# Gated causal cross-attention and quantized SwiGLU feed-forward block with layer norms

A Trainium2 kernel in raw Bass, and a series of changes to it. Each change is traced through the code, then its result is given.

The assertions fix eight batches of 256 rows by 256 columns, and each engine runs its own instruction stream with explicit semaphores. A loop of three trips with two parities pipelines layer norm, score and value matmuls, exponentials and the residual for the batches, while Vector, Scalar and Pool quantize the six gate and up weight slots. Buffers with suffix `p` alternate by batch, unit or chunk parity, and the eight PSUM banks each have a named role (`XT`, `CT`, `U`, `SC`, `VH`, `OUT`, `X2T`, `MISC`) until the feed-forward part reuses them. There, gate and up matmuls fill four banks per half, Silu writes `silu` and a product writes `hid`, and eight chunks are requantized, projected by `down`, scaled by `scale_out`, added to the residual by Pool and stored by the sync queue. Hand-overs, including a write followed by a read on one engine, are ordered by semaphore counts, many of which grow with the batch, unit or chunk index.

## The inputs

The reference program's inputs, by name, type and shape:

~~~text
x: float32 [8, 256, 256]
ctx_1024: float32 [8, 256, 256]
g_xattn: float32 [1]
g_ffn: float32 [1]
L0_xattn_Wq: float32 [256, 256]
L0_xattn_Wk: float32 [256, 256]
L0_xattn_Wv: float32 [256, 256]
L0_ffn_clip_x: float32 [1]
L0_ffn_clip_down: float32 [1]
L0_ffn_w_gate: float32 [704, 256]
L0_ffn_w_up: float32 [704, 256]
L0_ffn_w_down: float32 [256, 704]
~~~

## The kernel

This version passes the check below.

~~~python
from contextlib import ExitStack
import concourse.bass as bass
from concourse import mybir
P = 128
F32 = mybir.dt.float32
BF16 = mybir.dt.bfloat16
I16 = mybir.dt.int16
ALU = mybir.AluOpType
ACT = mybir.ActivationFunctionType
AX = mybir.AxisListType
QMAX = 127.0
LN_EPS = 1e-5
MASKED = -1e30
def at_least(engine, sem, value):
    if not isinstance(value, int) or value > 0:
        engine.wait_ge(sem, value)
def wait_alone(engine, sem, value, met):
    if not isinstance(value, int):
        engine.wait_ge(*met)
    engine.wait_ge(sem, value)
def gated_block(nc, x, ctx_in, g_xattn, g_ffn, Wq, Wk, Wv, clip_x, clip_down, w_gate, w_up, w_down, out):
    B, S, D = x.shape
    I = w_gate.shape[0]
    KT = D // P
    QT = S // P
    NT = B * QT
    HALF = B * S // 2
    CH = 512
    FULL = I // P
    REST = I - FULL * P
    SLOTS = FULL + 1
    assert S == 256 and D == 256 and REST == P // 2 and B % 2 == 0 and HALF == 2 * CH
    SCORE_SCALE = float(D) ** -0.5
    x_tiles = x.rearrange("b (t p) d -> p (b t) d", p=P)
    ctx_tiles = ctx_in.rearrange("b (t p) d -> p (b t) d", p=P)
    out_tiles = out.rearrange("b (t p) d -> p (b t) d", p=P).rearrange("p (s c) d -> p s c d", s=2)
    with ExitStack() as stack:
        def sb(name, shape, dt=F32):
            return stack.enter_context(nc.sbuf_tensor(name, shape, dt))
        def sem(name):
            return stack.enter_context(nc.semaphore(name))
        xs = sb("xs", [P, NT, D])
        ctx_nat = [sb(f"ctx_nat{p}", [P, QT, D]) for p in range(2)]
        wq_sb = sb("wq_sb", [P, KT, D])
        wk_sb = sb("wk_sb", [P, KT, D])
        wv_sb = sb("wv_sb", [P, KT, D])
        wgu = sb("wgu", [P, SLOTS, 2, D])
        wd = sb("wd", [P, KT, SLOTS * P])
        scalars = sb("scalars", [P, 4])
        tanh_g = sb("tanh_g", [P, 2])
        exp_clip = sb("exp_clip", [P, 2])
        one_exp = sb("one_exp", [P, 2])
        sig_clip = sb("sig_clip", [P, 2])
        clip_scale = sb("clip_scale", [P, 2])
        ident = sb("ident", [P, P])
        ident_bf = sb("ident_bf", [P, P], BF16)
        causal = sb("causal", [P, P], BF16)
        ones = sb("ones", [P, P])
        minus_half = sb("minus_half", [P, QT])
        a_sb = sb("a_sb", [P, KT, D])
        wvT = sb("wvT", [P, KT, D])
        bn1 = sb("bn1", [P, QT, 6])
        bn2 = sb("bn2", [P, QT, 6])
        mv1 = [sb(f"mv1_{p}", [P, QT, 2]) for p in range(2)]
        mv2 = [sb(f"mv2_{p}", [P, QT, 2]) for p in range(2)]
        var1 = [sb(f"var1_{p}", [P, QT]) for p in range(2)]
        var2 = [sb(f"var2_{p}", [P, QT]) for p in range(2)]
        rstd1 = [sb(f"rstd1_{p}", [P, QT]) for p in range(2)]
        rstd2 = [sb(f"rstd2_{p}", [P, QT]) for p in range(2)]
        xn = [sb(f"xn{p}", [P, QT, D]) for p in range(2)]
        xnT = [sb(f"xnT{p}", [P, KT, S]) for p in range(2)]
        ctxT = [sb(f"ctxT{p}", [P, KT, S]) for p in range(2)]
        uT = [sb(f"uT{p}", [P, KT, S]) for p in range(2)]
        neg_max = [sb(f"neg_max{p}", [P, QT]) for p in range(2)]
        row_sum = [sb(f"row_sum{p}", [P, QT]) for p in range(2)]
        inv_sum = [sb(f"inv_sum{p}", [P, QT]) for p in range(2)]
        probs0 = [sb(f"probs0_{p}", [P, S]) for p in range(2)]
        probs1 = [sb(f"probs1_{p}", [P, P]) for p in range(2)]
        vh = [sb(f"vh{p}", [P, QT, D]) for p in range(2)]
        xn2 = [sb(f"xn2_{p}", [P, QT, D]) for p in range(2)]
        xn2T = sb("xn2T", [P, KT, B * S])
        xmax = sb("xmax", [P, B])
        wmax = sb("wmax", [P, SLOTS, 2])
        wscale = sb("wscale", [P, SLOTS, 2])
        winv = sb("winv", [P, SLOTS, 2])
        wgu_i16 = sb("wgu_i16", [P, 2, 2, D], I16)
        wgu_q = sb("wgu_q", [P, SLOTS, 2, D], BF16)
        wdmax = sb("wdmax", [P, KT])
        wdscale = sb("wdscale", [P, KT])
        wdinv = sb("wdinv", [P, KT])
        wd_i16 = sb("wd_i16", [P, KT, SLOTS * P], I16)
        wd_q = sb("wd_q", [P, KT, SLOTS * P], BF16)
        wguT = sb("wguT", [P, SLOTS, 2, KT, P], BF16)
        wdT = sb("wdT", [P, SLOTS, D], BF16)
        wd_diag = sb("wd_diag", [P, KT, P])
        wd_row = sb("wd_row", [P, D])
        col_max = sb("col_max", [P, 2])
        one_max = sb("one_max", [1, 2])
        act_scale = sb("act_scale", [P, 2])
        act_inv = sb("act_inv", [P, 2])
        gu_scale = sb("gu_scale", [P, SLOTS, 2])
        xq_i16 = sb("xq_i16", [P, KT, B * S], I16)
        xq = sb("xq", [P, KT, B * S], BF16)
        silu = [sb(f"silu{p}", [P, HALF]) for p in range(2)]
        unit_scale = [sb(f"unit_scale{p}", [P, 1]) for p in range(2)]
        hid = sb("hid", [P, 2 * FULL + 1, HALF])
        hmax = sb("hmax", [P, 2 * FULL + 1])
        out_scale = sb("out_scale", [P, D])
        hq_i16 = [sb(f"hq_i16_{p}", [P, 2 * FULL + 1, P], I16) for p in range(2)]
        hq = [sb(f"hq{p}", [P, 2 * FULL + 1, P], BF16) for p in range(2)]
        ffn = [sb(f"ffn{p}", [P, 2, D]) for p in range(2)]
        res = [sb(f"res{p}", [P, 2, D]) for p in range(2)]
        ps = stack.enter_context(nc.psum_tensor("ps", [P, 8, CH], F32))
        XT, CT, U, SC, VH, OUT, X2T, MISC = range(8)
        def bank(n):
            return ps[:, n, :]
        def bank2(n):
            return ps[:, n, :].rearrange("p (t d) -> p t d", t=2)
        qkv_in = sem("qkv_in")
        scalars_in = sem("scalars_in")
        x_in = [sem(f"x_in{p}") for p in range(2)]
        c_in = [sem(f"c_in{p}") for p in range(2)]
        wgu_in = sem("wgu_in")
        wd_in = sem("wd_in")
        zeroed = sem("zeroed")
        consts = sem("consts")
        tanh_done = sem("tanh_done")
        exp_clip_done = sem("exp_clip_done")
        clip_step = sem("clip_step")
        wv_tr = sem("wv_tr")
        a_mm = sem("a_mm")
        wvT_ready = sem("wvT_ready")
        a_ready = sem("a_ready")
        bn1_done = sem("bn1_done")
        mv1_done = sem("mv1_done")
        var1_done = sem("var1_done")
        rstd1_done = sem("rstd1_done")
        xn_ready = sem("xn_ready")
        tr_done = sem("tr_done")
        xnT_ready = sem("xnT_ready")
        ctxT_ready = sem("ctxT_ready")
        u_done = sem("u_done")
        uT_ready = sem("uT_ready")
        scores_done = sem("scores_done")
        max_done = sem("max_done")
        exp_done = sem("exp_done")
        inv_sum_done = sem("inv_sum_done")
        vh_done = sem("vh_done")
        vh_ready = sem("vh_ready")
        attn_done = sem("attn_done")
        x1_done = sem("x1_done")
        bn2_done = sem("bn2_done")
        mv2_done = sem("mv2_done")
        var2_done = sem("var2_done")
        rstd2_done = sem("rstd2_done")
        xn2_ready = sem("xn2_ready")
        tr2_done = sem("tr2_done")
        xn2T_ready = sem("xn2T_ready")
        xmax_done = sem("xmax_done")
        wmax_done = sem("wmax_done")
        wscale_done = sem("wscale_done")
        winv_done = sem("winv_done")
        wint_done = sem("wint_done")
        wgu_q_done = [sem(f"wgu_q_done{p}") for p in range(2)]
        wdmax_done = sem("wdmax_done")
        wdscale_done = sem("wdscale_done")
        wdinv_done = sem("wdinv_done")
        wdint_done = sem("wdint_done")
        wd_q_done = sem("wd_q_done")
        wgu_tr = sem("wgu_tr")
        wguT_ready = sem("wguT_ready")
        wd_tr = sem("wd_tr")
        wdT_ready = sem("wdT_ready")
        wd_diag_done = sem("wd_diag_done")
        wd_row_mm = sem("wd_row_mm")
        wd_row_ready = sem("wd_row_ready")
        col_max_done = sem("col_max_done")
        max_turned = sem("max_turned")
        one_max_done = sem("one_max_done")
        max_spread = sem("max_spread")
        act_scale_done = sem("act_scale_done")
        act_inv_done = sem("act_inv_done")
        gu_scale_done = sem("gu_scale_done")
        xq_int_done = [sem(f"xq_int_done{p}") for p in range(2)]
        xq_ready = sem("xq_ready")
        gate_done = sem("gate_done")
        up_done = sem("up_done")
        silu_done = sem("silu_done")
        unit_scale_done = sem("unit_scale_done")
        hid_done = sem("hid_done")
        hmax_done = sem("hmax_done")
        out_scale_done = sem("out_scale_done")
        hq_int_act = sem("hq_int_act")
        hq_int_dve = sem("hq_int_dve")
        hq_ready = sem("hq_ready")
        down_done = sem("down_done")
        ffn_done = sem("ffn_done")
        res_done = sem("res_done")
        stored = [sem(f"stored{p}") for p in range(2)]
        block = stack.enter_context(nc.Block())
        @block.sync
        def _(sp):
            def load_x(b, j, p):
                at_least(sp, x_in[p], 16 * j)
                sp.dma_start(xs[:, bass.ds(QT * b, QT), :], x_tiles[:, bass.ds(QT * b, QT), :]).then_inc(x_in[p], 16)
            def load_ctx(b, j, p):
                at_least(sp, tr_done, b - 1)
                sp.dma_start(ctx_nat[p][:], ctx_tiles[:, bass.ds(QT * b, QT), :]).then_inc(c_in[p], 16)
            load_x(0, 0, 0)
            sp.dma_start(wk_sb[:], Wk.rearrange("(t p) d -> p t d", p=P)).then_inc(qkv_in, 16)
            load_ctx(0, 0, 0)
            load_x(1, 0, 1)
            load_ctx(1, 0, 1)
            for n, w in enumerate((w_gate, w_up)):
                sp.dma_start(wgu[:, 0:FULL, n, :],
                             w[0:FULL * P, :].rearrange("(t p) d -> p t d", p=P)).then_inc(wgu_in, 16)
                for q in range(2):
                    sp.dma_start(wgu[q * REST:(q + 1) * REST, FULL, n, :], w[FULL * P:I, :]).then_inc(wgu_in, 16)
            with sp.Fori(1, B // 2) as j:
                for p in range(2):
                    load_x(2 * j + p, j, p)
                    load_ctx(2 * j + p, j, p)
            wd_rows = w_down.rearrange("(t p) i -> p t i", p=P)
            sp.dma_start(wd[:, :, 0:I], wd_rows).then_inc(wd_in, 16)
            sp.dma_start(wd[:, :, I:SLOTS * P], wd_rows[:, :, FULL * P:I]).then_inc(wd_in, 16)
            def store(c, k, p):
                sp.wait_ge(res_done, c + 1)
                sp.dma_start(out_tiles[:, :, bass.ds(c, 1), :].rearrange("p s c d -> p s (c d)"),
                             res[p][:]).then_inc(stored[p], 16)
            with sp.Fori(0, 4) as k:
                for p in range(2):
                    store(2 * k + p, k, p)
            for p in range(2):
                sp.wait_ge(stored[p], 16 * 4)
        @block.gpsimd
        def _(pool):
            nc.gpsimd.memset(ident[:], 0.0).then_inc(zeroed, 1)
            nc.gpsimd.memset(causal[:], 0.0).then_inc(zeroed, 1)
            nc.gpsimd.memset(minus_half[:], -0.5).then_inc(consts, 1)
            nc.gpsimd.memset(ones[:], 1.0).then_inc(consts, 1)
            pool.wait_ge(zeroed, 2)
            nc.gpsimd.affine_select(out=ident[:], in_=ident[:], compare_op=ALU.not_equal, fill=1.0, base=0,
                                    pattern=[[-1, P]], channel_multiplier=1).then_inc(consts, 1)
            nc.gpsimd.affine_select(out=causal[:], in_=causal[:], compare_op=ALU.is_ge, fill=MASKED, base=0,
                                    pattern=[[1, P]], channel_multiplier=-1).then_inc(consts, 1)
            pool.wait_ge(consts, 4)
            nc.gpsimd.tensor_copy(ident_bf[:], ident[:]).then_inc(consts, 1)
            def rstd(b, p, var_done, var, dst, done):
                pool.wait_ge(var_done, b + 1)
                nc.gpsimd.tensor_tensor(dst[p][:], var[p][:], minus_half[:], ALU.pow).then_inc(done, 1)
            def weight_ints(s, p):
                pool.wait_ge(wint_done, s + 1)
                nc.gpsimd.tensor_copy(wgu_q[:, bass.ds(s, 1), :, :].rearrange("p s n d -> p (s n d)"),
                                      wgu_i16[:, p, :, :].rearrange("p n d -> p (n d)")).then_inc(wgu_q_done[p], 1)
            rstd(0, 0, var1_done, var1, rstd1, rstd1_done)
            rstd(1, 1, var1_done, var1, rstd1, rstd1_done)
            with pool.Fori(0, B // 2 - 1) as j:
                for p in range(2):
                    b = 2 * j + p
                    rstd(b + 2, p, var1_done, var1, rstd1, rstd1_done)
                    rstd(b, p, var2_done, var2, rstd2, rstd2_done)
                    weight_ints(b, p)
            rstd(B - 2, 0, var2_done, var2, rstd2, rstd2_done)
            pool.wait_ge(wdint_done, KT)
            nc.gpsimd.tensor_copy(wd_q[:], wd_i16[:]).then_inc(wd_q_done, 1)
            rstd(B - 1, 1, var2_done, var2, rstd2, rstd2_done)
            def add_residual(c, k, p):
                pool.wait_ge(ffn_done, c + 1)
                at_least(pool, stored[p], 16 * k)
                x1 = xs[:].rearrange("p (s c) d -> p s c d", s=2)[:, :, bass.ds(c, 1), :]
                nc.gpsimd.tensor_tensor(res[p][:], ffn[p][:], x1.rearrange("p s c d -> p s (c d)"),
                                        ALU.add).then_inc(res_done, 1)
            for p in range(2):
                add_residual(p, 0, p)
            with pool.Fori(1, 4) as k:
                for p in range(2):
                    add_residual(2 * k + p, k, p)
        @block.tensor
        def _(pe):
            def transposes(b, j, p):
                pe.wait_ge(xn_ready, b + 1)
                at_least(pe, xnT_ready, b)
                for e in range(KT):
                    for t in range(QT):
                        nc.tensor.transpose(bank2(XT)[:, e, t * P:(t + 1) * P], xn[p][:, t, e * P:(e + 1) * P],
                                            ident[:])
                pe.wait_ge(c_in[p], 16 * (j + 1))
                at_least(pe, ctxT_ready, b)
                for e in range(KT):
                    for t in range(QT):
                        last = nc.tensor.transpose(bank2(CT)[:, e, t * P:(t + 1) * P],
                                                   ctx_nat[p][:, t, e * P:(e + 1) * P], ident[:])
                last.then_inc(tr_done, 1)
            def project_queries(b, p):
                pe.wait_ge(xnT_ready, b + 1)
                at_least(pe, uT_ready, b)
                for f in range(KT):
                    for e in range(KT):
                        last = nc.tensor.matmul(bank2(U)[:, f, :], a_sb[:, e, f * P:(f + 1) * P], xnT[p][:, e, :],
                                                start=(e == 0), stop=(e == KT - 1))
                last.then_inc(u_done, 1)
            def scores(b, p):
                pe.wait_ge(uT_ready, b + 1)
                pe.wait_ge(ctxT_ready, b + 1)
                at_least(pe, exp_done, b)
                for k, (c0, n) in enumerate(((0, S), (S, P))):
                    for f in range(KT):
                        nc.tensor.matmul(bank(SC)[:, c0:c0 + n], ctxT[p][:, f, k * P:(k + 1) * P],
                                         uT[p][:, f, k * P:S], start=(f == 0), stop=False)
                    last = nc.tensor.matmul(bank(SC)[:, c0:c0 + P], ident_bf[:], causal[:], start=False, stop=True)
                last.then_inc(scores_done, 1)
            def values(b, p):
                pe.wait_ge(ctxT_ready, b + 1)
                at_least(pe, vh_ready, b)
                for k in range(QT):
                    for e in range(KT):
                        last = nc.tensor.matmul(bank2(VH)[:, k, :], ctxT[p][:, e, k * P:(k + 1) * P], wvT[:, e, :],
                                                start=(e == 0), stop=(e == KT - 1))
                last.then_inc(vh_done, 1)
            def attend(b, p):
                pe.wait_ge(exp_done, b + 1)
                pe.wait_ge(vh_ready, b + 1)
                at_least(pe, x1_done, b)
                nc.tensor.matmul(bank2(OUT)[:, 0, :], probs0[p][:, 0:P], vh[p][:, 0, :], start=True, stop=True)
                nc.tensor.matmul(bank2(OUT)[:, 1, :], probs0[p][:, P:S], vh[p][:, 0, :], start=True, stop=False)
                nc.tensor.matmul(bank2(OUT)[:, 1, :], probs1[p][:], vh[p][:, 1, :], start=False,
                                 stop=True).then_inc(attn_done, 1)
            def transposes2(b, p):
                pe.wait_ge(xn2_ready, b + 1)
                at_least(pe, xn2T_ready, b)
                for e in range(KT):
                    for t in range(QT):
                        last = nc.tensor.transpose(bank2(X2T)[:, e, t * P:(t + 1) * P],
                                                   xn2[p][:, t, e * P:(e + 1) * P], ident[:])
                last.then_inc(tr2_done, 1)
            pe.wait_ge(consts, 5)
            pe.wait_ge(qkv_in, 16 * 3)
            for h in range(KT):
                for e in range(KT):
                    last = nc.tensor.transpose(bank2(MISC)[:, e, h * P:(h + 1) * P], wv_sb[:, h, e * P:(e + 1) * P],
                                               ident[:])
            last.then_inc(wv_tr, 1)
            for e in range(KT):
                for h in range(KT):
                    last = nc.tensor.matmul(bank2(U)[:, e, :], wq_sb[:, h, e * P:(e + 1) * P], wk_sb[:, h, :],
                                            start=(h == 0), stop=(h == KT - 1))
            last.then_inc(a_mm, 1)
            transposes(0, 0, 0)
            pe.wait_ge(a_ready, 1)
            project_queries(0, 0)
            scores(0, 0)
            transposes(1, 0, 1)
            pe.wait_ge(wvT_ready, 1)
            values(0, 0)
            project_queries(1, 1)
            with pe.Fori(0, B // 2 - 1) as j:
                for p in range(2):
                    b = 2 * j + p
                    attend(b, p)
                    scores(b + 1, 1 - p)
                    transposes(b + 2, j + 1, p)
                    values(b + 1, 1 - p)
                    project_queries(b + 2, p)
                    transposes2(b, p)
            attend(B - 2, 0)
            scores(B - 1, 1)
            values(B - 1, 1)
            for p in range(2):
                pe.wait_ge(wgu_q_done[p], SLOTS // 2)
            pe.wait_ge(uT_ready, B)
            for n, bk in enumerate((XT, CT, U)):
                view = ps[:, bk, :].bitcast(BF16).rearrange("p (s n k i) -> p s n k i", s=2, n=2, k=KT)
                for s in range(2):
                    for g in range(2):
                        for k in range(KT):
                            last = nc.tensor.transpose(view[:, s, g, k, :],
                                                       wgu_q[:, 2 * n + s, g, k * P:(k + 1) * P], ident_bf[:])
                last.then_inc(wgu_tr, 1)
            transposes2(B - 2, 0)
            attend(B - 1, 1)
            pe.wait_ge(wd_q_done, 1)
            for n, bk in enumerate((SC, MISC)):
                view = ps[:, bk, :].bitcast(BF16)[:, 0:3 * D].rearrange("p (s h) -> p s h", s=3)
                for s in range(3):
                    i0 = (3 * n + s) * P
                    for t in range(KT):
                        last = nc.tensor.transpose(view[:, s, t * P:(t + 1) * P], wd_q[:, t, i0:i0 + P], ident_bf[:])
                last.then_inc(wd_tr, 1)
            pe.wait_ge(wd_diag_done, 1)
            nc.tensor.matmul(bank(VH)[:, 0:D], ones[:], wd_diag[:].rearrange("p t i -> p (t i)"), start=True,
                             stop=True).then_inc(wd_row_mm, 1)
            transposes2(B - 1, 1)
            def spread_max(n, bk):
                pe.wait_ge(col_max_done, n + 1)
                nc.tensor.transpose(ps[0:1, bk, 0:P], col_max[:, n:n + 1], ident[:]).then_inc(max_turned, 1)
                pe.wait_ge(one_max_done, n + 1)
                nc.tensor.matmul(ps[:, bk, P:P + 1], ones[0:1, :], one_max[0:1, n:n + 1], start=True,
                                 stop=True).then_inc(max_spread, 1)
            spread_max(0, OUT)
            pe.wait_ge(wguT_ready, 3)
            pe.wait_ge(wd_row_ready, 1)
            pe.wait_ge(act_scale_done, 1)
            pe.wait_ge(wdT_ready, 2)
            pe.wait_ge(xn2T_ready, B)
            def hidden(i, n, half):
                for g, (free, done) in enumerate(((silu_done, gate_done), (hid_done, up_done))):
                    at_least(pe, free, n - 1)
                    for c in range(2):
                        if isinstance(n, int) and g == 0:
                            pe.wait_ge(xq_ready, 2 * half + c + 1)
                        for k in range(KT):
                            col = (2 * half + c) * CH
                            last = nc.tensor.matmul(
                                bank(4 * half + 2 * g + c),
                                wguT[:, bass.ds(i, 1), g, k, :].rearrange("p s i -> p (s i)"),
                                xq[:, k, col:col + CH], start=(k == 0), stop=(k == KT - 1))
                    last.then_inc(done, 1)
            for half in range(2):
                hidden(0, half, half)
            with pe.Fori(1, FULL) as i:
                for half in range(2):
                    hidden(i, 2 * i + half, half)
            for g, (free, done) in enumerate(((silu_done, gate_done), (hid_done, up_done))):
                pe.wait_ge(free, 2 * FULL - 1)
                for c in range(2):
                    for half in range(2):
                        rows = slice(half * REST, (half + 1) * REST)
                        for k in range(KT):
                            col = (2 * half + c) * CH
                            last = nc.tensor.matmul(ps[rows, 2 * g + c, :], wguT[:, FULL, g, k, rows],
                                                    xq[:, k, col:col + CH], start=(k == 0), stop=(k == KT - 1))
                last.then_inc(done, 1)
            pe.wait_ge(hid_done, 2 * FULL)
            spread_max(1, 7)
            def down(c, p):
                pe.wait_ge(hq_ready, c + 1)
                at_least(pe, ffn_done, c - 1)
                for half in range(2):
                    dst = bank(2 * p + half)[:, 0:D]
                    for i in range(FULL):
                        nc.tensor.matmul(dst, hq[p][:, 2 * i + half, :], wdT[:, i, :], start=(i == 0), stop=False)
                    rows = slice(half * REST, (half + 1) * REST)
                    last = nc.tensor.matmul(dst, hq[p][rows, 2 * FULL, :], wdT[rows, FULL, :], start=False, stop=True)
                last.then_inc(down_done, 1)
            for p in range(2):
                down(p, p)
            with pe.Fori(1, 4) as k:
                for p in range(2):
                    down(2 * k + p, p)
        @block.scalar
        def _(act):
            act.dma_start(wq_sb[:], Wq.rearrange("(t p) d -> p t d", p=P)).then_inc(qkv_in, 16)
            act.dma_start(wv_sb[:], Wv.rearrange("(t p) d -> p t d", p=P)).then_inc(qkv_in, 16)
            for n, s in enumerate((g_xattn, g_ffn, clip_x, clip_down)):
                act.dma_start(scalars[:, n:n + 1], s.rearrange("(a b) -> a b", a=1).to_broadcast([P, 1])).then_inc(
                    scalars_in, 16)
            def xnT_out(b, p):
                act.wait_ge(tr_done, b + 1)
                nc.scalar.copy(xnT[p][:], bank2(XT)).then_inc(xnT_ready, 1)
            def ctxT_out(b, p):
                act.wait_ge(tr_done, b + 1)
                nc.scalar.copy(ctxT[p][:], bank2(CT)).then_inc(ctxT_ready, 1)
            def uT_out(b, p):
                act.wait_ge(u_done, b + 1)
                nc.scalar.copy(uT[p][:], bank2(U)).then_inc(uT_ready, 1)
            def exponentials(b, p):
                act.wait_ge(max_done, b + 1)
                nc.scalar.activation(probs0[p][:], bank(SC)[:, 0:S], ACT.Exp, bias=neg_max[p][:, 0:1],
                                     accum_out=row_sum[p][:, 0:1])
                nc.scalar.activation(probs1[p][:], bank(SC)[:, S:S + P], ACT.Exp, bias=neg_max[p][:, 1:2],
                                     accum_out=row_sum[p][:, 1:2]).then_inc(exp_done, 1)
            def values_out(b, p):
                act.wait_ge(vh_done, b + 1)
                act.wait_ge(inv_sum_done, b + 1)
                for k in range(QT):
                    last = nc.scalar.activation(vh[p][:, k, :], bank2(VH)[:, k, :], ACT.Copy,
                                                scale=inv_sum[p][:, k:k + 1])
                last.then_inc(vh_ready, 1)
            def xn2T_out(b, p):
                wait_alone(act, tr2_done, b + 1, (scalars_in, 16))
                nc.scalar.copy(xn2T[:, :, bass.ds(b * S, S)], bank2(X2T)).then_inc(xn2T_ready, 1)
            def weight_ints(s, j, p):
                act.wait_ge(winv_done, s + 1)
                wait_alone(act, wgu_q_done[p], j, (scalars_in, 16))
                for g in range(2):
                    last = nc.scalar.activation(wgu_i16[:, p, g, :],
                                                wgu[:, bass.ds(s, 1), g, :].rearrange("p s d -> p (s d)"), ACT.Copy,
                                                scale=winv[:, bass.ds(s, 1), g])
                last.then_inc(wint_done, 1)
            act.wait_ge(scalars_in, 16 * 4)
            nc.scalar.activation(tanh_g[:], scalars[:, 0:2], ACT.Tanh).then_inc(tanh_done, 1)
            nc.scalar.activation(exp_clip[:], scalars[:, 2:4], ACT.Exp, scale=-1.0).then_inc(exp_clip_done, 1)
            act.wait_ge(wv_tr, 1)
            act.wait_ge(tanh_done, 1)
            nc.scalar.activation(wvT[:], bank2(MISC), ACT.Copy, scale=tanh_g[:, 0:1]).then_inc(wvT_ready, 1)
            act.wait_ge(a_mm, 1)
            nc.scalar.activation(a_sb[:], bank2(U), ACT.Copy, scale=SCORE_SCALE).then_inc(a_ready, 1)
            xnT_out(0, 0)
            ctxT_out(0, 0)
            uT_out(0, 0)
            xnT_out(1, 1)
            exponentials(0, 0)
            ctxT_out(1, 1)
            values_out(0, 0)
            uT_out(1, 1)
            with act.Fori(0, B // 2 - 1) as j:
                for p in range(2):
                    b = 2 * j + p
                    xnT_out(b + 2, p)
                    exponentials(b + 1, 1 - p)
                    ctxT_out(b + 2, p)
                    values_out(b + 1, 1 - p)
                    uT_out(b + 2, p)
                    xn2T_out(b, p)
                    weight_ints(b, j, p)
            exponentials(B - 1, 1)
            values_out(B - 1, 1)
            act.wait_ge(wdinv_done, 1)
            for t in range(KT):
                nc.scalar.activation(wd_i16[:, t, :], wd[:, t, :], ACT.Copy, scale=wdinv[:, t:t + 1]).then_inc(
                    wdint_done, 1)
            for n, bk in enumerate((XT, CT, U)):
                act.wait_ge(wgu_tr, n + 1)
                nc.scalar.copy(wguT[:, 2 * n:2 * n + 2].rearrange("p s n k i -> p (s n k i)"),
                               ps[:, bk, :].bitcast(BF16)).then_inc(wguT_ready, 1)
            xn2T_out(B - 2, 0)
            for n, bk in enumerate((SC, MISC)):
                act.wait_ge(wd_tr, n + 1)
                nc.scalar.copy(wdT[:, 3 * n:3 * n + 3, :].rearrange("p s h -> p (s h)"),
                               ps[:, bk, :].bitcast(BF16)[:, 0:3 * D]).then_inc(wdT_ready, 1)
            act.wait_ge(wd_row_mm, 1)
            nc.scalar.copy(wd_row[:], bank(VH)[:, 0:D]).then_inc(wd_row_ready, 1)
            xn2T_out(B - 1, 1)
            act.wait_ge(act_inv_done, 1)
            for c in (1, 3):
                act.wait_ge(xn2T_ready, B)
                nc.scalar.activation(xq_i16[:, :, c * CH:(c + 1) * CH], xn2T[:, :, c * CH:(c + 1) * CH], ACT.Copy,
                                     scale=act_inv[:, 0:1]).then_inc(xq_int_done[1], 1)
            def silu_unit(i, n, half):
                nc.scalar.copy(unit_scale[half][:], gu_scale[:, bass.ds(i, 1), 0]).then_inc(unit_scale_done, 1)
                at_least(act, hid_done, n - 1)
                act.wait_ge(gate_done, n + 1)
                act.wait_ge(unit_scale_done, n + 1)
                nc.scalar.activation(silu[half][:], ps[:, 4 * half:4 * half + 2, :].rearrange("p c n -> p (c n)"),
                                     ACT.Silu, scale=unit_scale[half][:]).then_inc(silu_done, 1)
            act.wait_ge(gu_scale_done, 1)
            for half in range(2):
                silu_unit(0, half, half)
            with act.Fori(1, FULL) as i:
                for half in range(2):
                    silu_unit(i, 2 * i + half, half)
            silu_unit(FULL, 2 * FULL, 0)
            act.wait_ge(act_inv_done, 2)
            def hidden_ints(c, p):
                at_least(act, hq_ready, c - 1)
                act.wait_ge(act_inv_done, 2)
                nc.scalar.activation(hq_i16[p][:, 0:ACT_SLOTS, :], hid[:, 0:ACT_SLOTS, bass.ds(c * P, P)], ACT.Copy,
                                     scale=act_inv[:, 1:2]).then_inc(hq_int_act, 1)
            for p in range(2):
                hidden_ints(p, p)
            with act.Fori(1, 4) as k:
                for p in range(2):
                    hidden_ints(2 * k + p, p)
        @block.vector
        def _(dve):
            def stats1(b, j, p):
                wait_alone(dve, x_in[p], 16 * (j + 1), (x_in[p], 16))
                for t in range(QT):
                    last = nc.vector.bn_stats(bn1[:, t, :],
                                              xs[:, bass.ds(QT * b + t, 1), :].rearrange("p t d -> p (t d)"))
                last.then_inc(bn1_done, 1)
            def variance1(b, p):
                for t in range(QT):
                    last = nc.vector.bn_aggr(mv1[p][:, t, :], bn1[:, t, :])
                last.then_inc(mv1_done, 1)
                dve.wait_ge(mv1_done, b + 1)
                nc.vector.tensor_scalar(var1[p][:], mv1[p][:, :, 1], LN_EPS, None, ALU.add).then_inc(var1_done, 1)
            def apply1(b, p):
                dve.wait_ge(rstd1_done, b + 1)
                at_least(dve, tr_done, b - 1)
                for t in range(QT):
                    last = nc.vector.tensor_scalar(xn[p][:, t, :],
                                                   xs[:, bass.ds(QT * b + t, 1), :].rearrange("p t d -> p (t d)"),
                                                   mv1[p][:, t, 0:1], rstd1[p][:, t:t + 1], ALU.subtract, ALU.mult)
                last.then_inc(xn_ready, 1)
            def row_max(b, p):
                dve.wait_ge(scores_done, b + 1)
                nc.vector.tensor_reduce(neg_max[p][:, 0:1], bank(SC)[:, 0:S], AX.X, ALU.max, negate=True)
                nc.vector.tensor_reduce(neg_max[p][:, 1:2], bank(SC)[:, S:S + P], AX.X, ALU.max,
                                        negate=True).then_inc(max_done, 1)
            def invert_sum(b, p):
                dve.wait_ge(exp_done, b + 1)
                nc.vector.reciprocal(inv_sum[p][:], row_sum[p][:]).then_inc(inv_sum_done, 1)
            def residual(b):
                dve.wait_ge(attn_done, b + 1)
                rows = xs[:, bass.ds(QT * b, QT), :]
                nc.vector.tensor_tensor(rows, bank2(OUT), rows, ALU.add).then_inc(x1_done, 1)
            def stats2(b, p):
                for t in range(QT):
                    last = nc.vector.bn_stats(bn2[:, t, :],
                                              xs[:, bass.ds(QT * b + t, 1), :].rearrange("p t d -> p (t d)"))
                last.then_inc(bn2_done, 1)
            def variance2(b, p):
                for t in range(QT):
                    last = nc.vector.bn_aggr(mv2[p][:, t, :], bn2[:, t, :])
                last.then_inc(mv2_done, 1)
                dve.wait_ge(mv2_done, b + 1)
                nc.vector.tensor_scalar(var2[p][:], mv2[p][:, :, 1], LN_EPS, None, ALU.add).then_inc(var2_done, 1)
            def apply2(b, p):
                dve.wait_ge(rstd2_done, b + 1)
                for t in range(QT):
                    last = nc.vector.tensor_scalar(xn2[p][:, t, :],
                                                   xs[:, bass.ds(QT * b + t, 1), :].rearrange("p t d -> p (t d)"),
                                                   mv2[p][:, t, 0:1], rstd2[p][:, t:t + 1], ALU.subtract, ALU.mult)
                last.then_inc(xn2_ready, 1)
            def largest2(b, p):
                dve.wait_ge(xn2_ready, b + 1)
                nc.vector.tensor_reduce(xmax[:, bass.ds(b, 1)], xn2[p][:].rearrange("p t d -> p (t d)"), AX.X,
                                        ALU.max, apply_absolute_value=True).then_inc(xmax_done, 1)
            def weight_scales(s):
                dve.wait_ge(wgu_in, 16 * 6)
                here = (slice(None), bass.ds(s, 1), slice(None))
                nc.vector.tensor_reduce(wmax[here].rearrange("p s n -> p (s n)"),
                                        wgu[:, bass.ds(s, 1), :, :].rearrange("p s n d -> p (s n) d"), AX.X, ALU.max,
                                        apply_absolute_value=True).then_inc(wmax_done, 1)
                dve.wait_ge(wmax_done, s + 1)
                nc.vector.tensor_scalar(wscale[here], wmax[here], 1.0 / QMAX, None, ALU.mult).then_inc(wscale_done, 1)
                dve.wait_ge(wscale_done, s + 1)
                nc.vector.reciprocal(winv[here], wscale[here]).then_inc(winv_done, 1)
            for p in range(2):
                stats1(p, 0, p)
                dve.wait_ge(bn1_done, p + 1)
                variance1(p, p)
                apply1(p, p)
            dve.wait_ge(exp_clip_done, 1)
            nc.vector.tensor_scalar(one_exp[:], exp_clip[:], 1.0, None, ALU.add).then_inc(clip_step, 1)
            dve.wait_ge(clip_step, 1)
            nc.vector.reciprocal(sig_clip[:], one_exp[:]).then_inc(clip_step, 1)
            dve.wait_ge(clip_step, 2)
            nc.vector.tensor_scalar(clip_scale[:], sig_clip[:], 1.0 / QMAX, None, ALU.mult).then_inc(clip_step, 1)
            row_max(0, 0)
            invert_sum(0, 0)
            with dve.Fori(0, B // 2 - 1) as j:
                for p in range(2):
                    b = 2 * j + p
                    stats1(b + 2, j + 1, p)
                    dve.wait_ge(bn1_done, b + 3)
                    residual(b)
                    variance1(b + 2, p)
                    apply1(b + 2, p)
                    dve.wait_ge(x1_done, b + 1)
                    row_max(b + 1, 1 - p)
                    stats2(b, p)
                    dve.wait_ge(bn2_done, b + 1)
                    invert_sum(b + 1, 1 - p)
                    variance2(b, p)
                    apply2(b, p)
                    largest2(b, p)
                    weight_scales(b)
            residual(B - 2)
            dve.wait_ge(x1_done, B - 1)
            row_max(B - 1, 1)
            stats2(B - 2, 0)
            dve.wait_ge(bn2_done, B - 1)
            invert_sum(B - 1, 1)
            variance2(B - 2, 0)
            dve.wait_ge(wd_in, 16 * 2)
            nc.vector.tensor_reduce(wdmax[:], wd[:], AX.X, ALU.max, apply_absolute_value=True).then_inc(wdmax_done, 1)
            dve.wait_ge(wdmax_done, 1)
            nc.vector.tensor_scalar(wdscale[:], wdmax[:], 1.0 / QMAX, None, ALU.mult).then_inc(wdscale_done, 1)
            dve.wait_ge(wdscale_done, 1)
            nc.vector.reciprocal(wdinv[:], wdscale[:]).then_inc(wdinv_done, 1)
            apply2(B - 2, 0)
            largest2(B - 2, 0)
            for t in range(KT):
                last = nc.vector.tensor_scalar(wd_diag[:, t, :], ident[:], wdscale[:, t:t + 1], None, ALU.mult)
            last.then_inc(wd_diag_done, 1)
            residual(B - 1)
            dve.wait_ge(x1_done, B)
            stats2(B - 1, 1)
            dve.wait_ge(bn2_done, B)
            variance2(B - 1, 1)
            apply2(B - 1, 1)
            largest2(B - 1, 1)
            def global_scale(n, bk, parts, parts_done, count):
                dve.wait_ge(parts_done, count)
                nc.vector.tensor_reduce(col_max[:, n:n + 1], parts, AX.X, ALU.max).then_inc(col_max_done, 1)
                dve.wait_ge(max_turned, n + 1)
                nc.vector.tensor_reduce(one_max[0:1, n:n + 1], ps[0:1, bk, 0:P], AX.X, ALU.max).then_inc(
                    one_max_done, 1)
                dve.wait_ge(max_spread, n + 1)
                dve.wait_ge(clip_step, 3)
                nc.vector.tensor_scalar(act_scale[:, n:n + 1], ps[:, bk, P:P + 1], clip_scale[:, n:n + 1], None,
                                        ALU.mult).then_inc(act_scale_done, 1)
                dve.wait_ge(act_scale_done, n + 1)
                nc.vector.reciprocal(act_inv[:, n:n + 1], act_scale[:, n:n + 1]).then_inc(act_inv_done, 1)
            global_scale(0, OUT, xmax[:], xmax_done, B)
            dve.wait_ge(act_inv_done, 1)
            dve.wait_ge(xn2T_ready, B)
            for c in (0, 1, 2, 3):
                cols = (slice(None), slice(None), slice(c * CH, (c + 1) * CH))
                if c % 2 == 0:
                    nc.vector.tensor_scalar(xq_i16[cols], xn2T[cols], act_inv[:, 0:1], None, ALU.mult).then_inc(
                        xq_int_done[0], 1)
                dve.wait_ge(xq_int_done[c % 2], c // 2 + 1)
                nc.vector.tensor_scalar(xq[cols], xq_i16[cols], QMAX, -QMAX - 1, ALU.min, ALU.max).then_inc(
                    xq_ready, 1)
                if c == 0:
                    nc.vector.tensor_scalar(gu_scale[:], wscale[:], act_scale[:, 0:1], None, ALU.mult).then_inc(
                        gu_scale_done, 1)
            def product(i, n, half):
                dve.wait_ge(up_done, n + 1)
                dve.wait_ge(silu_done, n + 1)
                nc.vector.scalar_tensor_tensor(
                    out=hid[:, bass.ds(n, 1), :].rearrange("p s n -> p (s n)"),
                    in0=ps[:, 4 * half + 2:4 * half + 4, :].rearrange("p c n -> p (c n)"),
                    scalar=gu_scale[:, bass.ds(i, 1), 1], in1=silu[half][:], op0=ALU.mult,
                    op1=ALU.mult).then_inc(hid_done, 1)
            def largest_hidden(n):
                dve.wait_ge(hid_done, n + 1)
                nc.vector.tensor_reduce(hmax[:, bass.ds(n, 1)],
                                        hid[:, bass.ds(n, 1), :].rearrange("p s n -> p (s n)"), AX.X, ALU.max,
                                        apply_absolute_value=True).then_inc(hmax_done, 1)
            dve.wait_ge(gu_scale_done, 1)
            product(0, 0, 0)
            product(0, 1, 1)
            largest_hidden(0)
            with dve.Fori(1, FULL) as i:
                for half in range(2):
                    product(i, 2 * i + half, half)
                    largest_hidden(2 * i + half - 1)
            product(FULL, 2 * FULL, 0)
            largest_hidden(2 * FULL - 1)
            largest_hidden(2 * FULL)
            global_scale(1, 7, hmax[:], hmax_done, 2 * FULL + 1)
            dve.wait_ge(wd_row_ready, 1)
            dve.wait_ge(tanh_done, 1)
            nc.vector.tensor_scalar(out_scale[:], wd_row[:], act_scale[:, 1:2], tanh_g[:, 1:2], ALU.mult,
                                    ALU.mult).then_inc(out_scale_done, 1)
            dve.wait_ge(act_inv_done, 2)
            def hidden_ints(c, p):
                at_least(dve, down_done, c - 1)
                nc.vector.tensor_scalar(hq_i16[p][:, ACT_SLOTS:, :], hid[:, ACT_SLOTS:, bass.ds(c * P, P)],
                                        act_inv[:, 1:2], None, ALU.mult).then_inc(hq_int_dve, 1)
                dve.wait_ge(hq_int_dve, c + 1)
                dve.wait_ge(hq_int_act, c + 1)
                nc.vector.tensor_scalar(hq[p][:], hq_i16[p][:], QMAX, -QMAX - 1, ALU.min, ALU.max).then_inc(
                    hq_ready, 1)
            def scale_out(c, p):
                dve.wait_ge(down_done, c + 1)
                at_least(dve, res_done, c - 1)
                for half in range(2):
                    last = nc.vector.tensor_tensor(ffn[p][:, half, :], bank(2 * p + half)[:, 0:D], out_scale[:], ALU.mult)
                last.then_inc(ffn_done, 1)
            dve.wait_ge(out_scale_done, 1)
            hidden_ints(0, 0)
            hidden_ints(1, 1)
            scale_out(0, 0)
            with dve.Fori(1, 4) as k:
                hidden_ints(2 * k, 0)
                scale_out(2 * k - 1, 1)
                hidden_ints(2 * k + 1, 1)
                scale_out(2 * k, 0)
            scale_out(7, 1)
ACT_SLOTS = 7
_INS = ["x", "ctx_1024", "g_xattn", "g_ffn", "L0_xattn_Wq", "L0_xattn_Wk", "L0_xattn_Wv", "L0_ffn_clip_x",
        "L0_ffn_clip_down", "L0_ffn_w_gate", "L0_ffn_w_up", "L0_ffn_w_down"]
def kernel(**inputs):
    import numpy as np
    import concourse.bacc as bacc
    from concourse.bass_utils import run_bass_kernel_spmd
    nc = bacc.Bacc("TRN2", target_bir_lowering=False, num_devices=1)
    arrays, args = {}, []
    for name in _INS:
        a = np.ascontiguousarray(inputs[name])
        arrays[f"in_{name}"] = a
        args.append(nc.dram_tensor(f"in_{name}", a.shape, mybir.dt.from_np(a.dtype), kind="ExternalInput").ap())
    shape = np.shape(inputs["x"])
    out = nc.dram_tensor("out_0", shape, F32, kind="ExternalOutput").ap()
    gated_block(nc, *args, out)
    r = run_bass_kernel_spmd(nc, [arrays], core_ids=[0])
    return r.results[0]["out_0"]
~~~

## The check

Each version is built for the chip and then run in the instruction-level simulator with its race detector on. The run must end, and the outputs must be finite and agree with the reference within bounds. A version can fail by a data race (a PSUM bank conflict among them), a semaphore race, a deadlock, NaN or inf, wrong values, a read of memory that it has not written, or a refusal by the build. The simulator fills memory that was never written with NaN and refuses most reads of bytes that still belong to an earlier tile.

## Change 1, to the kernel above

~~~diff
--- before.py
+++ after.py
@@ -481,7 +481,7 @@
                 nc.scalar.copy(xn2T[:, :, bass.ds(b * S, S)], bank2(X2T)).then_inc(xn2T_ready, 1)
             def weight_ints(s, j, p):
                 act.wait_ge(winv_done, s + 1)
-                wait_alone(act, wgu_q_done[p], j, (scalars_in, 16))
+                act.wait_ge(wgu_q_done[p], j)
                 for g in range(2):
                     last = nc.scalar.activation(wgu_i16[:, p, g, :],
                                                 wgu[:, bass.ds(s, 1), g, :].rearrange("p s d -> p (s d)"), ACT.Copy,
@@ -537,12 +537,10 @@
                 nc.scalar.activation(xq_i16[:, :, c * CH:(c + 1) * CH], xn2T[:, :, c * CH:(c + 1) * CH], ACT.Copy,
                                      scale=act_inv[:, 0:1]).then_inc(xq_int_done[1], 1)
             def silu_unit(i, n, half):
-                nc.scalar.copy(unit_scale[half][:], gu_scale[:, bass.ds(i, 1), 0]).then_inc(unit_scale_done, 1)
+                act.wait_ge(gate_done, n + 1)
                 at_least(act, hid_done, n - 1)
-                act.wait_ge(gate_done, n + 1)
-                act.wait_ge(unit_scale_done, n + 1)
                 nc.scalar.activation(silu[half][:], ps[:, 4 * half:4 * half + 2, :].rearrange("p c n -> p (c n)"),
-                                     ACT.Silu, scale=unit_scale[half][:]).then_inc(silu_done, 1)
+                                     ACT.Silu, scale=gu_scale[:, bass.ds(i, 1), 0]).then_inc(silu_done, 1)
             act.wait_ge(gu_scale_done, 1)
             for half in range(2):
                 silu_unit(0, half, half)
@@ -553,7 +551,6 @@
             act.wait_ge(act_inv_done, 2)
             def hidden_ints(c, p):
                 at_least(act, hq_ready, c - 1)
-                act.wait_ge(act_inv_done, 2)
                 nc.scalar.activation(hq_i16[p][:, 0:ACT_SLOTS, :], hid[:, 0:ACT_SLOTS, bass.ds(c * P, P)], ACT.Copy,
                                      scale=act_inv[:, 1:2]).then_inc(hq_int_act, 1)
             for p in range(2):
~~~

In the scalar engine's code, this change waits directly on `wgu_q_done[p]` in `weight_ints`, drops the `unit_scale` copy so that `silu_unit` scales from `gu_scale` with its waits reordered, and drops a repeated `act_inv_done` wait. Two things are to be checked: whether the Silu activation can read `gu_scale` at a register-held offset behind `silu_unit`'s register-valued waits, and whether `weight_ints` overwrites `wgu_i16` only after Pool has read it.

`gu_scale` is written once, by the Vector `tensor_scalar` that increments `gu_scale_done`, and `act.wait_ge(gu_scale_done, 1)` stands before the first `silu_unit`. The operand `gu_scale[:, bass.ds(i, 1), 0]` starts 8·i bytes into a row, a multiple of its 4-byte element; `weight_ints` already passes a scale in that form, `winv[:, bass.ds(s, 1), g]`. Unit n waits for `gate_done` at n + 1, so its two gate banks are complete, and for `hid_done` at n - 1, so product n - 2 has read `silu[half]`. Both waits must pass before the Silu starts, so their order changes nothing and the read is safe; `product` already takes register-held operands behind two such waits.

`weight_ints` fills `wgu_i16[:, p]` once per trip j. Pool's copy of it increments `wgu_q_done[p]` once per trip, so the copies of trips 0 to j - 1 make exactly j. At j = 0 the wait asks for 0, and no earlier reader exists. The dropped `scalars_in` wait was already met by `act.wait_ge(scalars_in, 16 * 4)`.

The removed `act_inv_done` wait repeats one that stands on the same queue before the first `hidden_ints`.

Verdict: it passes the check.

Result: the version passed the check.

## Change 2, to the kernel above

~~~diff
--- before.py
+++ after.py
@@ -436,7 +436,7 @@
                 pe.wait_ge(hq_ready, c + 1)
                 at_least(pe, ffn_done, c - 1)
                 for half in range(2):
-                    dst = bank(2 * p + half)[:, 0:D]
+                    dst = bank2(p)[:, half, :]
                     for i in range(FULL):
                         nc.tensor.matmul(dst, hq[p][:, 2 * i + half, :], wdT[:, i, :], start=(i == 0), stop=False)
                     rows = slice(half * REST, (half + 1) * REST)
@@ -750,7 +750,7 @@
                 dve.wait_ge(down_done, c + 1)
                 at_least(dve, res_done, c - 1)
                 for half in range(2):
-                    last = nc.vector.tensor_tensor(ffn[p][:, half, :], bank(2 * p + half)[:, 0:D], out_scale[:], ALU.mult)
+                    last = nc.vector.tensor_tensor(ffn[p][:, half, :], bank2(p)[:, half, :], out_scale[:], ALU.mult)
                 last.then_inc(ffn_done, 1)
             dve.wait_ge(out_scale_done, 1)
             hidden_ints(0, 0)
~~~

The change places both halves of a down-projection chunk in one PSUM bank, `bank2(p)`, for the matmuls in `down` and the reads in `scale_out`. Two things are to be checked: whether the `start=True` of the second half leaves the finished first half of that bank intact, and whether the bank that `down` writes is never one that `scale_out` or an earlier reader is still reading.

Half 0 ends its group with `stop=True` before half 1 is issued, and no later matmul of the chunk adds to columns 0 to 255. The `start=True` of half 1 clears the bank's written-bits and leaves its data, so the clearing itself does not damage half 0.

`down` for chunk c waits for `ffn_done` at c - 1, when `scale_out` of chunk c - 2 has read bank p; `scale_out` waits for `down_done` at c + 1. The Silu reads of banks 0 and 1 precede `hid_done` 11, which precedes the first `hq_ready`. No reader overlaps.

The tensor engine conflicts with itself. The last matmul of half 0 takes `rows` 0:64 and that of half 1 takes 64:128, and both now write 256 columns of bank p on all 128 partitions. The Trainium skill, page "PSUM — Partial Sum Buffer", says different row tiles may not access one bank at the same time and leaves the synchronization to software. Between the two stand five full-height matmuls and no wait, so chunk 0 already races in bank 0.

Verdict: it fails with a data race.

Result: the version failed with a data race.

~~~text
PsumBankConflict: PSUM bank conflict (core 0): PE WRITE(ps) and the earlier PE WRITE(ps) both use PSUM bank 0, partitions 0-31, and nothing orders them: the earlier instruction is PE instruction #383 and engine PE is only synchronized with PE instructions through #377. PSUM collision: two Tensor Engine matmuls from different row tiles (stationary operands at SBUF partitions 0 and 64, tiling mode 64x128) write the same PSUM bank quadrant (partitions 0-127 and 0-127) without ordering. The PE array runs different row tiles of one tiling mode concurrently; on trn2 this is NRT error 1004 (PSUM_COLLISION) at 4 or more fp32 columns per matmul and silently wrong sums at 1-2 columns. Order the two with a semaphore wait, or put them on different banks. (neuron-cc's scheduler fences such pairs, in a pass concourse does not run; Tile serializes the accesses to each PSUM bank.)
[cut]
~~~

## Change 3, on top of change 1

~~~diff
--- before.py
+++ after.py
@@ -15,9 +15,9 @@
     if not isinstance(value, int) or value > 0:
         engine.wait_ge(sem, value)
 def wait_alone(engine, sem, value, met):
+    engine.wait_ge(sem, value)
     if not isinstance(value, int):
         engine.wait_ge(*met)
-    engine.wait_ge(sem, value)
 def gated_block(nc, x, ctx_in, g_xattn, g_ffn, Wq, Wk, Wv, clip_x, clip_down, w_gate, w_up, w_down, out):
     B, S, D = x.shape
     I = w_gate.shape[0]
@@ -102,7 +102,6 @@
         xq_i16 = sb("xq_i16", [P, KT, B * S], I16)
         xq = sb("xq", [P, KT, B * S], BF16)
         silu = [sb(f"silu{p}", [P, HALF]) for p in range(2)]
-        unit_scale = [sb(f"unit_scale{p}", [P, 1]) for p in range(2)]
         hid = sb("hid", [P, 2 * FULL + 1, HALF])
         hmax = sb("hmax", [P, 2 * FULL + 1])
         out_scale = sb("out_scale", [P, D])
@@ -481,7 +480,7 @@
                 nc.scalar.copy(xn2T[:, :, bass.ds(b * S, S)], bank2(X2T)).then_inc(xn2T_ready, 1)
             def weight_ints(s, j, p):
                 act.wait_ge(winv_done, s + 1)
-                act.wait_ge(wgu_q_done[p], j)
+                wait_alone(act, wgu_q_done[p], j, (scalars_in, 16))
                 for g in range(2):
                     last = nc.scalar.activation(wgu_i16[:, p, g, :],
                                                 wgu[:, bass.ds(s, 1), g, :].rearrange("p s d -> p (s d)"), ACT.Copy,
@@ -537,8 +536,8 @@
                 nc.scalar.activation(xq_i16[:, :, c * CH:(c + 1) * CH], xn2T[:, :, c * CH:(c + 1) * CH], ACT.Copy,
                                      scale=act_inv[:, 0:1]).then_inc(xq_int_done[1], 1)
             def silu_unit(i, n, half):
-                act.wait_ge(gate_done, n + 1)
                 at_least(act, hid_done, n - 1)
+                wait_alone(act, gate_done, n + 1, (scalars_in, 16))
                 nc.scalar.activation(silu[half][:], ps[:, 4 * half:4 * half + 2, :].rearrange("p c n -> p (c n)"),
                                      ACT.Silu, scale=gu_scale[:, bass.ds(i, 1), 0]).then_inc(silu_done, 1)
             act.wait_ge(gu_scale_done, 1)
@@ -551,6 +550,7 @@
             act.wait_ge(act_inv_done, 2)
             def hidden_ints(c, p):
                 at_least(act, hq_ready, c - 1)
+                act.wait_ge(act_inv_done, 2)
                 nc.scalar.activation(hq_i16[p][:, 0:ACT_SLOTS, :], hid[:, 0:ACT_SLOTS, bass.ds(c * P, P)], ACT.Copy,
                                      scale=act_inv[:, 1:2]).then_inc(hq_int_act, 1)
             for p in range(2):
@@ -566,7 +566,7 @@
                     last = nc.vector.bn_stats(bn1[:, t, :],
                                               xs[:, bass.ds(QT * b + t, 1), :].rearrange("p t d -> p (t d)"))
                 last.then_inc(bn1_done, 1)
-            def variance1(b, p):
+                wait_alone(dve, bn1_done, b + 1, (x_in[p], 16))
                 for t in range(QT):
                     last = nc.vector.bn_aggr(mv1[p][:, t, :], bn1[:, t, :])
                 last.then_inc(mv1_done, 1)
@@ -593,11 +593,12 @@
                 rows = xs[:, bass.ds(QT * b, QT), :]
                 nc.vector.tensor_tensor(rows, bank2(OUT), rows, ALU.add).then_inc(x1_done, 1)
             def stats2(b, p):
+                wait_alone(dve, x1_done, b + 1, (x_in[p], 16))
                 for t in range(QT):
                     last = nc.vector.bn_stats(bn2[:, t, :],
                                               xs[:, bass.ds(QT * b + t, 1), :].rearrange("p t d -> p (t d)"))
                 last.then_inc(bn2_done, 1)
-            def variance2(b, p):
+                wait_alone(dve, bn2_done, b + 1, (x_in[p], 16))
                 for t in range(QT):
                     last = nc.vector.bn_aggr(mv2[p][:, t, :], bn2[:, t, :])
                 last.then_inc(mv2_done, 1)
@@ -624,11 +625,10 @@
                 nc.vector.tensor_scalar(wscale[here], wmax[here], 1.0 / QMAX, None, ALU.mult).then_inc(wscale_done, 1)
                 dve.wait_ge(wscale_done, s + 1)
                 nc.vector.reciprocal(winv[here], wscale[here]).then_inc(winv_done, 1)
-            for p in range(2):
-                stats1(p, 0, p)
-                dve.wait_ge(bn1_done, p + 1)
-                variance1(p, p)
-                apply1(p, p)
+            stats1(0, 0, 0)
+            apply1(0, 0)
+            stats1(1, 0, 1)
+            apply1(1, 1)
             dve.wait_ge(exp_clip_done, 1)
             nc.vector.tensor_scalar(one_exp[:], exp_clip[:], 1.0, None, ALU.add).then_inc(clip_step, 1)
             dve.wait_ge(clip_step, 1)
@@ -641,26 +641,18 @@
                 for p in range(2):
                     b = 2 * j + p
                     stats1(b + 2, j + 1, p)
-                    dve.wait_ge(bn1_done, b + 3)
                     residual(b)
-                    variance1(b + 2, p)
                     apply1(b + 2, p)
-                    dve.wait_ge(x1_done, b + 1)
                     row_max(b + 1, 1 - p)
                     stats2(b, p)
-                    dve.wait_ge(bn2_done, b + 1)
                     invert_sum(b + 1, 1 - p)
-                    variance2(b, p)
                     apply2(b, p)
                     largest2(b, p)
                     weight_scales(b)
             residual(B - 2)
-            dve.wait_ge(x1_done, B - 1)
             row_max(B - 1, 1)
             stats2(B - 2, 0)
-            dve.wait_ge(bn2_done, B - 1)
             invert_sum(B - 1, 1)
-            variance2(B - 2, 0)
             dve.wait_ge(wd_in, 16 * 2)
             nc.vector.tensor_reduce(wdmax[:], wd[:], AX.X, ALU.max, apply_absolute_value=True).then_inc(wdmax_done, 1)
             dve.wait_ge(wdmax_done, 1)
@@ -673,10 +665,7 @@
                 last = nc.vector.tensor_scalar(wd_diag[:, t, :], ident[:], wdscale[:, t:t + 1], None, ALU.mult)
             last.then_inc(wd_diag_done, 1)
             residual(B - 1)
-            dve.wait_ge(x1_done, B)
             stats2(B - 1, 1)
-            dve.wait_ge(bn2_done, B)
-            variance2(B - 1, 1)
             apply2(B - 1, 1)
             largest2(B - 1, 1)
             def global_scale(n, bk, parts, parts_done, count):
@@ -747,7 +736,7 @@
                 dve.wait_ge(down_done, c + 1)
                 at_least(dve, res_done, c - 1)
                 for half in range(2):
-                    last = nc.vector.tensor_tensor(ffn[p][:, half, :], bank(2 * p + half)[:, 0:D], out_scale[:], ALU.mult)
+                    last = nc.vector.tensor_tensor(ffn[p][:, half, :], bank2(p)[:, half, :], out_scale[:], ALU.mult)
                 last.then_inc(ffn_done, 1)
             dve.wait_ge(out_scale_done, 1)
             hidden_ints(0, 0)
~~~

The change folds `variance1` and `variance2` into `stats1` and `stats2`, reorders `wait_alone` and uses it in more places, drops the `unit_scale` buffers, and makes `scale_out` read `bank2(p)`. Two things are to be checked: whether each `bn_aggr` runs only after the `bn1` or `bn2` statistics it reads have landed, and whether `scale_out` reads the PSUM columns that `down` wrote.

Each `stats1` call increments `bn1_done` once, in the order b = 0 to 7, and `wait_alone(dve, bn1_done, b + 1, (x_in[p], 16))` stands before its `bn_aggr` pair. `stats2` does the same with `bn2_done`, after a wait for `x1_done` at b + 1. `wait_alone` now issues its constant wait second, but both still precede the next instruction. Every `bn_aggr` finds its statistics landed.

`down` still writes `bank(2 * p + half)[:, 0:D]`: banks 0 and 1 for even chunks, 2 and 3 for odd ones. `scale_out` reads `bank2(p)`: bank 0 for even, bank 1 for odd. In trip k = 1, `scale_out(1, 1)` waits for `down_done` 2 and reads bank 1. Ahead of it, `hidden_ints(2, 0)` raised `hq_ready` to 3; with `ffn_done` 1 from `scale_out(0, 0)` this releases `down(2, 0)`, whose half 1 writes bank 1. Neither waits for the other, so they race in that bank.

`scale_out(0, 0)` also takes half 1 from columns 256 to 511 of bank 0, which `down` never writes; those wrong values show only in the final comparison, after the race.

Verdict: it fails with a data race.

Result: the version failed with a data race.

~~~text
PsumBankConflict: PSUM bank conflict (core 0): DVE READ(ps) and the earlier PE WRITE(ps) both use PSUM bank 1, partitions 0-31, and nothing orders them: the earlier instruction is PE instruction #412 and engine DVE is only synchronized with PE instructions through #401. Two engines may not access one 2048-byte PSUM bank within the same 32-partition quadrant at the same time, reads included and whether or not their bytes overlap (here partitions 0-127 on PE and 0-127 on DVE): the bank is one single-ported RAM per partition and the hardware does not arbitrate. On trn2 the NEFF runs to completion and NRT reports TRAINIUM_NC_ERROR_TYPE_PSUM_COLLISION (NRT_EXEC_COMPLETED_WITH_ERR, code 1004), a colliding read can return corrupted data and a colliding Activation or DVE write is mostly dropped; measured for every pairing of a PE write, an Activation read or write and a DVE read or write in one block, clean across quadrants and across banks. Order the two with a semaphore wait, or put them on different banks. (neuron-cc's scheduler fences such pairs, in a pass concourse does not run; Tile serializes the accesses to each PSUM bank.)
[cut]
~~~

## Change 4, to the kernel above

~~~diff
--- before.py
+++ after.py
@@ -376,6 +376,7 @@
                             last = nc.tensor.transpose(view[:, s, g, k, :],
                                                        wgu_q[:, 2 * n + s, g, k * P:(k + 1) * P], ident_bf[:])
                 last.then_inc(wgu_tr, 1)
+            pe.wait_ge(xn2T_ready, B - 2)
             transposes2(B - 2, 0)
             attend(B - 1, 1)
             pe.wait_ge(wd_q_done, 1)
@@ -389,6 +390,7 @@
             pe.wait_ge(wd_diag_done, 1)
             nc.tensor.matmul(bank(VH)[:, 0:D], ones[:], wd_diag[:].rearrange("p t i -> p (t i)"), start=True,
                              stop=True).then_inc(wd_row_mm, 1)
+            pe.wait_ge(xn2T_ready, B - 1)
             transposes2(B - 1, 1)
             def spread_max(n, bk):
                 pe.wait_ge(col_max_done, n + 1)
@@ -479,9 +481,8 @@
             def xn2T_out(b, p):
                 wait_alone(act, tr2_done, b + 1, (scalars_in, 16))
                 nc.scalar.copy(xn2T[:, :, bass.ds(b * S, S)], bank2(X2T)).then_inc(xn2T_ready, 1)
-            def weight_ints(s, j, p):
+            def weight_ints(s, p):
                 act.wait_ge(winv_done, s + 1)
-                wait_alone(act, wgu_q_done[p], j, (scalars_in, 16))
                 for g in range(2):
                     last = nc.scalar.activation(wgu_i16[:, p, g, :],
                                                 wgu[:, bass.ds(s, 1), g, :].rearrange("p s d -> p (s d)"), ACT.Copy,
@@ -512,7 +513,7 @@
                     values_out(b + 1, 1 - p)
                     uT_out(b + 2, p)
                     xn2T_out(b, p)
-                    weight_ints(b, j, p)
+                    weight_ints(b, p)
             exponentials(B - 1, 1)
             values_out(B - 1, 1)
             act.wait_ge(wdinv_done, 1)
@@ -676,10 +677,7 @@
                 last = nc.vector.tensor_scalar(wd_diag[:, t, :], ident[:], wdscale[:, t:t + 1], None, ALU.mult)
             last.then_inc(wd_diag_done, 1)
             residual(B - 1)
-            dve.wait_ge(x1_done, B)
             stats2(B - 1, 1)
-            dve.wait_ge(bn2_done, B)
-            variance2(B - 1, 1)
             apply2(B - 1, 1)
             largest2(B - 1, 1)
             def global_scale(n, bk, parts, parts_done, count):
@@ -750,7 +748,7 @@
                 dve.wait_ge(down_done, c + 1)
                 at_least(dve, res_done, c - 1)
                 for half in range(2):
-                    last = nc.vector.tensor_tensor(ffn[p][:, half, :], bank(2 * p + half)[:, 0:D], out_scale[:], ALU.mult)
+                    last = nc.vector.tensor_tensor(ffn[p][:, half, :], bank2(p)[:, half, :], out_scale[:], ALU.mult)
                 last.then_inc(ffn_done, 1)
             dve.wait_ge(out_scale_done, 1)
             hidden_ints(0, 0)
~~~

The change adds two `xn2T_ready` waits on the tensor engine, removes a `wgu_q_done` wait, takes `variance2(B - 1, 1)` and two waits out of the vector tail, and makes `scale_out` read `bank2(p)`. Two things are to be checked: whether `var2_done` reaches every count that Pool's `rstd` waits for, and whether `scale_out` reads the PSUM columns that `down` wrote.

`variance2` increments `var2_done` once per call: six calls in the loop and one for batch 6 make 7. Pool's `rstd(B - 1, 1, var2_done, var2, rstd2, rstd2_done)` waits for 8, so `rstd2_done` stays at 7. `apply2(B - 1, 1)` waits for `rstd2_done` 8, and the Vector queue stops there for good.

`down` writes banks 0 and 1 for even chunks and 2 and 3 for odd ones, while `scale_out` reads both halves from bank 0 or bank 1. Half 1 of chunk 0 would come from columns 256 to 511 of bank 0, which `down` never fills. This second fault lies behind the stopped `apply2` and is never reached.

A third fault comes earlier on the same queue. `residual(B - 1)` writes row slots 14 and 15 of `xs`, and the next Vector instruction is the first `bn_stats` of `stats2(B - 1, 1)`, which reads slot 14. No line between them waits for `x1_done` 8. The Trainium skill, page "VectorE: DVE Perf Modes", says the pipeline drain does not make such a read safe. The data race on `xs` is met before the deadlock.

Verdict: it fails with a data race.

Result: the version failed with a data race.

~~~text
RaceCondition: Single-core race (core 0)
READ(xs) without proper synchronization with prior op WRITE(xs) which is DVE instruction #170, but this READ is only synchronized with DVE instructions through #166.
Prior Instruction I-1195 : DVE TensorTensor wait:S[attn_done]>=8 out=[dt.float32@xs_set+3584:[[4096, 128], [1, 512]]] in=[dt.float32@ps_set+2560:[[4096, 128], [1, 512]], dt.float32@xs_set+3584:[[4096, 128], [1, 512]]] op=AluOpType.add  update:S[x1_done]++1
Current Instruction I-1196 : DVE BNStats out=[dt.float32@bn2_set:[[12, 128], [1, 6]]] in=[dt.float32@xs_set+3584:[[4096, 128], [1, 256]]] 
~~~
